# A change to a kernel

A Trainium2 kernel in raw Bass. Each change is traced through the code before it is run; then its result is given, and at the end why.

## The inputs

From the reference program:

~~~python
kernel_name = 'mk_metaformer_d1_conv_nchw96_r2_35d614'
~~~

The reference program's inputs, by name, type and shape:

~~~text
x: float32 [4, 48, 128, 128]
L0_conv_w_pc: float32 [12, 12, 3, 3]
L0_conv_w_in: float32 [254, 48, 1, 1]
L0_conv_fft_w: float32 [254, 1, 1, 8, 5]
L0_conv_w_out: float32 [48, 127, 1, 1]
L0_ffn_W1: float32 [192, 48]
L0_ffn_b1: float32 [192]
L0_ffn_W2: float32 [48, 192]
L0_ffn_b2: float32 [48]
~~~

## The kernel

This version passes the check below. Parts that the changes do not touch are left out, as marked.

~~~python
from contextlib import ExitStack
import numpy as np
import concourse.bass as bass
from concourse import mybir
F32 = mybir.dt.float32
F16 = mybir.dt.float16
F8 = mybir.dt.float8e5
ALU = mybir.AluOpType
ACT = mybir.ActivationFunctionType
AX_X = mybir.AxisListType.X
BATCH, CH, H, W = 4, 48, 128, 128
CC = CH // 4
HID2 = 2 * int(CH * 2.66)
HID = HID2 // 2
FF = 4 * CH
PATCH = 8
NF = PATCH * PATCH
PX = 128
TW = 2 * PATCH
PAIRS = W // TW
BAND = PATCH * W
SPI = H // (2 * PATCH)
STEPS = BATCH * SPI
HALF = 64
SPAN = HALF + CH
PW = W + 2
PR = H + 2
PLANE = BATCH * PR * PW
SROW = 2 * PATCH
CG = SROW // 2
SCALE = 1024.0
FSCALE = 0.125
REST = CH - CC
KC = CH + CC
KSPAN = HALF + KC
def transform_constants():
# ... lines 37 to 39 left out
    rows, norms, pick = [], [], []
# ... lines 41 to 43 left out
    def weight(u, v):
        g = np.zeros((8, 5))
        g[u, v] += 0.5 if v in (0, 4) else 1.0
        if v in (0, 4):
            g[-u % 8, v] += 0.5
        return g.ravel()
# ... lines 50 to 52 left out
        for wave in (cos8, sin8):
            rows.append(wave[(u * r + v * c) % 8]); norms.append(32.0); pick.append(weight(u, v))
    basis = np.stack(rows)
    fwd = np.zeros((8, 2, 8, 2, NF))
    inv = np.zeros((2, NF, 8, 2, 8))
    for p in range(2):
        fwd[:, p, :, p] = basis.transpose(1, 2, 0) * FSCALE
        inv[p, :, :, p] = basis / np.array(norms)[:, None, None] / (SCALE * FSCALE)
    sel = np.concatenate([np.stack(pick)] * 2).T
    f32 = lambda a: np.ascontiguousarray(a, np.float32)
    return f32(fwd.reshape(PX, 2 * NF)), f32(inv.reshape(2 * NF, PX)), f32(sel), np.eye(128, dtype=np.float32)
def metaformer_kernel(nc, x, w_pc, w_in, fft_w, w_out, w1, b1, w2, b2, fwd_d, inv_d, sel_d, eye_d, out):
    with ExitStack() as ctx:
        def sb(name, shape, dt=F32):
            return ctx.enter_context(nc.sbuf_tensor(name, shape, dt))
        def sem(name):
            return ctx.enter_context(nc.semaphore(name))
        eye = sb("eye", [128, 128])
        fwd = sb("fwd", [PX, 2 * NF])
        inv = sb("inv", [2 * NF, PX])
        sel = sb("sel", [40, 2 * NF])
        raw_in = sb("raw_in", [HID, 2, KC])
        raw_fft = sb("raw_fft", [HID, 2, 40])
# ... lines 76 to 86 left out
        wout = sb("wout", [HID, HALF])
# ... lines 88 to 90 left out
        l2 = sb("l2", [128, 3, 128], F8)
        neg_half = sb("neg_half", [128, 2 * PAIRS])
        zero_row = sb("zero_row", [96, PW], F16)
        xin = sb("xin", [128, 2, BAND])
        xord = sb("xord", [128, BAND])
        xres = sb("xres", [128, 2, BAND])
# ... lines 97 to 100 left out
        rm = sb("rm", [128, 2, 2, PAIRS])
        rm_t = sb("rm_t", [32, 128])
        zpix = sb("zpix", [128, 2, PAIRS, 128])
# ... lines 104 to 108 left out
        colt = sb("colt", [9 * CC, 2, 2, PAIRS, PX], F16)
        zh = sb("zh", [128, PAIRS, 128], F16)
        zl = sb("zl", [128, PAIRS, 128], F16)
        gmix = sb("gmix", [128, 2, 4, 256])
        gact = sb("gact", [HID, 2, 512])
        hbuf = sb("hbuf", [HID, 2, 2, 4, PX])
        tch = sb("tch", [128, 4, PAIRS, PX])
# ... lines 116 to 122 left out
        hid8 = sb("hid8", [128, 6, 512], F8)
        y16 = sb("y16", [SPAN, PAIRS, PX], F16)
        ob = sb("ob", [SPAN, BAND])
        bank = [ctx.enter_context(nc.psum_tensor(f"misc{i}", [128, 512], F32)) for i in range(4)]
        mixp = [ctx.enter_context(nc.psum_tensor(f"mixp{i}", [128, 512], F32)) for i in range(2)]
        inva = ctx.enter_context(nc.psum_tensor("inva", [128, 512], F32))
        invb = ctx.enter_context(nc.psum_tensor("invb", [128, 512], F32))
        rm_d = nc.dram_tensor("rm_scratch", [2, 2, SROW, W], F32).ap()
        cz_d = nc.dram_tensor("cz_scratch", [2, CC, BATCH * PR, PW], F16).ap()
        eye_in = sem("eye_in")
# ... lines 133 to 145 left out
        coef_done = sem("coef_done")
        mix_done = sem("mix_done")
        inv_done = sem("inv_done")
        proj_done = sem("proj_done")
        rmT_done = sem("rmT_done")
# ... lines 151 to 154 left out
        xord_ready = sem("xord_ready")
        xpix_ready = sem("xpix_ready")
        conv_read = sem("conv_read")
        hi_ready = sem("hi_ready")
        gelu_ready = sem("gelu_ready")
        rmT_ready = sem("rmT_ready")
        tpix_ready = sem("tpix_ready")
# ... lines 162 to 164 left out
        y16_ready = sem("y16_ready")
# ... lines 166 to 175 left out
        lo_ready = sem("lo_ready")
# ... lines 177 to 188 left out
        mr_half = sem("mr_half")
# ... lines 190 to 200 left out
        def upto(count, most=None):
            if not isinstance(count, int):
                return count
            return max(count if most is None else min(count, most), 0)
        FIRST, LAST = 8, STEPS - 4
        TOTAL = STEPS + 6
        UNROLL = 4
        def live(t, behind):
            u, c = t
            return (not isinstance(u, int)) or 0 <= c - behind < STEPS
        def at(t, behind):
            u, c = t
            return c - behind if isinstance(u, int) else UNROLL * u + (c - behind)
        def nth(t, behind):
            u, c = t
            return (c - behind) // 2 if isinstance(u, int) else UNROLL // 2 * u + (c - behind) // 2
        def ring(t, behind, size=2):
            return (t[1] - behind) % size
        def run(eng, step, setup=None, first=None):
            for t in range(FIRST):
                if t == first:
                    setup()
                step((0, t))
            with eng.Fori(0, (LAST - FIRST) // UNROLL) as u:
                for c in range(UNROLL):
                    step((u, FIRST + c))
            for t in range(LAST, TOTAL):
                step((0, t))
        def image(n):
            return n // SPI
        halves = lambda t: t.rearrange("p i (j c) -> p (i j) c", j=2)
        tiles = lambda t: t.rearrange("p (r i w) -> p i r w", r=PATCH, w=TW)
        by_step = lambda d: d.rearrange("b c (s j r) w -> b s j c (r w)", s=SPI, j=2)
        xv, ov = by_step(x), by_step(out)
        x_rows = x.rearrange("b c (s g q) w -> b s c g (q w)", s=SPI, g=CG)
        def rows16(n):
            return n * SROW + image(n) * 2
        @block.sync
        def _(sp):
            def load_x(t, behind):
                n = at(t, behind)
                for j in range(2):
                    sp.dma_start(xin[HALF * j:HALF * j + CH, ring(t, behind), :],
                                 xv[image(n), n % SPI, j]).then_inc(x_in[ring(t, behind)], 16)
            def load_cx(t, behind):
                n = at(t, behind)
                sp.dma_start(cx[:], x_rows[image(n), n % SPI, 0:CC]).then_inc(cx_in, 16)
            def load_res(t, behind):
                n = at(t, behind)
                for j in range(2):
                    sp.dma_start(xres[HALF * j:HALF * j + CH, ring(t, behind), :],
                                 xv[image(n), n % SPI, j]).then_inc(xres_in[ring(t, behind)], 16)
            sp.dma_start(eye[:], eye_d).then_inc(eye_in, 16)
            sp.wait_ge(x_zeroed, 1)
            load_x((0, 0), 0)
# ... lines 256 to 283 left out
            def step(t):
                a, n, m, k, l = (at(t, d) for d in (0, 3, 4, 5, 6))
                if live(t, -1):
                    sp.wait_ge(xord_ready, upto(a))
                    sp.sem_inc(sp_held, 1)
                    load_x(t, -1)
                if live(t, 3):
                    sp.wait_ge(tch_ready, upto(2 * (n - 1)))
                    sp.sem_inc(sp_held, 1)
                    load_res(t, 3)
                if live(t, 0) and not (isinstance(a, int) and a == 0):
                    sp.wait_ge(cmul, upto(a))
                    sp.sem_inc(sp_held, 1)
                    load_cx(t, 0)
                if live(t, 1):
                    sp.wait_ge(cz_ready, upto(a))
                    sp.sem_inc(sp_held, 1)
                    for part in range(2):
                        dst = cz_d[part, :, bass.ds(rows16(at(t, 1)) + 1, SROW), :]
                        sp.dma_start(dst.rearrange("c (g q) w -> c g (q w)", g=CG),
                                     cz16[:, part].rearrange("p q w -> p (q w)")).then_inc(cz_out, 16)
                if live(t, 2):
                    c = at(t, 2)
                    sp.wait_ge(cz_out, upto(32 * (c + 2), 32 * STEPS))
                    sp.sem_inc(sp_held, 1)
                    sp.wait_ge(colt_ready, upto(4 * c))
                    sp.sem_inc(sp_held, 1)
                    for part in range(2):
                        for dx in range(3):
                            src = bass.AP(cz_d.tensor, part * CC * PLANE + rows16(c) * PW + dx,
                                          [[PLANE, CC], [PW, 3], [1, SROW * PW - 2]])
                            sp.dma_start(im2col[dx * 3 * CC:(dx + 1) * 3 * CC, part, 0:SROW * PW - 2], src)\
                              .then_inc(col_in, 16)
                if live(t, 6):
                    sp.wait_ge(out_ready, upto(l + 1))
                    sp.sem_inc(sp_held, 1)
                    for j in range(2):
                        sp.dma_start(ov[image(l), l % SPI, j], ob[HALF * j:HALF * j + CH, :])\
                          .then_inc(out_stored, 16)
                if isinstance(t[0], int) and t[1] == 0:
                    setup()
                if live(t, 0):
                    sp.wait_ge(rmT_ready, upto(a + 1))
                    for kind in range(2):
                        for j in range(2):
                            q = (kind * 2 + j) * PAIRS
                            dst = rm_d[ring(t, 0), kind, j * PATCH:(j + 1) * PATCH]
                            sp.dma_start(dst.rearrange("r (i w) -> i r w", w=TW),
                                         rm_t[q:q + PAIRS, :].rearrange("i (r w) -> i r w", w=TW))\
                              .then_inc(rm_out, 16)
                    sp.wait_ge(rm_out, upto(64 * (a + 1)))
                    sp.wait_ge(csub, upto(a))
                    sp.sem_inc(sp_held, 1)
                    for kind in range(2):
                        src = rm_d[ring(t, 0), kind].rearrange("(g q) w -> g (q w)", g=CG)
                        sp.dma_start(crm[:, kind, :], src.unsqueeze(0).to_broadcast([CC, CG, 2 * W]))\
                          .then_inc(rm_in, 16)
# ... lines 341 to 345 left out
        def _(pe):
            def setup():
                pe.wait_ge(const_in, 16 * (9 + 3 + 5))
                for g in range(2):
                    pe.transpose(inva[0:KC, g * HID:(g + 1) * HID], raw_in[:, g, :], eye[0:HID, 0:HID])
                    pe.transpose(inva[0:40, HID2 + g * HID:HID2 + (g + 1) * HID], raw_fft[:, g, :], eye[0:HID, 0:HID])
                pe.transpose(invb[0:HID, 0:CH], raw_out[:], eye[0:CH, 0:CH])
                for g in range(2):
                    pe.transpose(invb[0:CH, 64 + g * 96:64 + (g + 1) * 96], raw_w1[:, g, :], eye[0:96, 0:96])
                pe.transpose(mixp[0][0:128, 0:CH], raw_w2[:, 0:128], eye[0:CH, 0:CH])
                pe.transpose(mixp[0][0:64, 64:64 + CH], raw_w2[:, 128:FF], eye[0:CH, 0:CH]).then_inc(wT, 1)
                pe.wait_ge(wT_out, 1)
                pe.matmul(mixp[1][:, 0:HID2], sel[:], wt32[:], start=True, stop=True).then_inc(wT, 1)
            def mix(t, s):
                n = at(t, 3)
                if s == 0:
                    pe.wait_ge(lo_ready, upto(2 * n + 2))
                pe.wait_ge(gmix_ready, upto(8 * n + 2 * s))
                for e in range(2):
                    for zpart, wpart in ((zh, 0), (zl, 0), (zh, 1), (zl, 1)):
                        for q in range(2):
                            r0 = HALF * q
                            mm = pe.matmul(mixp[q][:, e * HID2:(e + 1) * HID2],
                                           zpart[r0:r0 + KC, 2 * s + e, :], win[r0:r0 + KC, wpart, :],
                                           start=(e == 0 and zpart is zh and wpart == 0),
                                           stop=(zpart is zl and wpart == 1), skip_group_check=True)
                            if e == 1 and zpart is zl and wpart == 1:
                                mm.then_inc(mix_done, 1)
            def inverse(t, behind, s):
                n = at(t, behind)
                pe.wait_ge(gmix_ready, upto(8 * n + 2 * s + 2))
                pe.wait_ge(gelu_ready, upto(4 * n + s))
                for q in range(4):
                    mm = pe.matmul(inva[0:HID, q * PX:(q + 1) * PX], gmix[:, s % 2, q, 0:HID], inv[:],
                                   start=True, stop=True, skip_group_check=True)
                mm.then_inc(inv_done, 1)
                pe.wait_ge(h_ready, upto(4 * n + s))
                for q in range(4):
                    mm = pe.matmul(invb[0:HID, q * PX:(q + 1) * PX], gmix[:, s % 2, q, HID:HID2], inv[:],
                                   start=True, stop=True, skip_group_check=True)
                mm.then_inc(inv_done, 1)
            def project(t, half, dst):
                m = at(t, 4)
                pe.wait_ge(h_ready, upto(4 * m + 2 * half + 2))
                for j in range(2):
                    mm = pe.matmul(dst[HALF * j:HALF * j + HALF, :], wout[:], hbuf[:, half, j, :, :],
                                   start=True, stop=True, skip_group_check=True)
                mm.then_inc(proj_done, 1)
            def hidden(t, c, g, dst):
                pe.sem_inc(pe_held, 1)
                pe.matmul(dst[:], l1[0:SPAN, g, :], q8[:, 4 * c:4 * c + 4, :], start=True, stop=True,
                          skip_group_check=True).then_inc(hid_done, 1)
            def step(t):
                a, n, m, k, l = (at(t, d) for d in (0, 3, 4, 5, 6))
                peeled = isinstance(t[0], int)
                if peeled:
                    before = lambda behind: min(t[1] - behind, STEPS)
                    pe.wait_ge(xpix_ready, upto(2 * before(0)))
                    pe.wait_ge(rmT_ready, upto(before(0)))
                    pe.wait_ge(conv_read, upto(before(3)))
                    pe.wait_ge(lo_ready, upto(2 * before(3)))
                    pe.wait_ge(tpix_ready, upto(2 * before(4)))
                    pe.wait_ge(tch_ready, upto(2 * before(4)))
                    pe.wait_ge(q8_ready, upto(2 * before(5)))
                    pe.wait_ge(hid16_ready, upto(6 * before(5)))
                    pe.wait_ge(y16_ready, upto(2 * before(6)))
                if live(t, 0):
                    if not peeled:
# ... lines 414 to 417 left out
                    for i in range(PAIRS):
                        mm = pe.transpose(bank[i // 4][:, (i % 4) * 128:(i % 4) * 128 + SPAN],
                                          xord[0:SPAN, i * PX:(i + 1) * PX], eye[0:SPAN, 0:SPAN])
                        if i % 4 == 3:
                            mm.then_inc(xT_done, 1)
                if live(t, 3):
                    if not peeled:
# ... lines 425 to 428 left out
                    for i in range(PAIRS):
                        for j in range(2):
                            q = (i * 2 + j) * 2 * CC
                            for part in range(2):
                                mm = pe.matmul(bank[2][:, q:q + 2 * CC], colt[:, part, j, i, :],
                                               wpc[:].rearrange("p a c -> p (a c)"),
                                               start=(i == 0 and j == 0 and part == 0), stop=(part == 1),
                                               skip_group_check=True)
                    mm.then_inc(conv_done, 1)
                if live(t, 3):
                    if not peeled:
                        pe.wait_ge(rmT_ready, upto(a))
                    pe.wait_ge(xpix_ready, upto(2 * a + 1, 2 * STEPS))
                    pe.wait_ge(conv_read, upto(n + 1))
                    pe.wait_ge(zpix_ready, upto(n + 1))
                    for i in range(PAIRS):
                        mm = pe.matmul(bank[(3, 0)[i // 4]][0:KSPAN, (i % 4) * PX:(i % 4 + 1) * PX],
                                       zpix[:, ring(t, 3), i, 0:KSPAN], fwd[:], start=True, stop=True,
                                       skip_group_check=True)
                        if i % 4 == 3:
                            mm.then_inc(coef_done, 1)
                if live(t, 4):
                    inverse(t, 4, 3)
                if live(t, 6):
# ... lines 453 to 456 left out
                    for c in range(2):
                        for g in range(2):
                            r0 = HALF * g
                            pe.matmul(bank[1 + c][r0:r0 + HALF, :], l2[:, g, r0:r0 + HALF], hid8[:, 3 * c + g, :],
                                      start=True, stop=False, skip_group_check=True)
                    for c in range(2):
                        mm = pe.matmul(bank[1 + c][:], l2[:, 2, :], hid8[:, 3 * c + 2, :],
                                       start=False, stop=True, skip_group_check=True)
                        mm.then_inc(y_done, 1)
                if live(t, 4):
                    pe.wait_ge(lo_ready, upto(2 * n + 1, 2 * STEPS))
                    project(t, 0, bank[3])
                if live(t, 3):
                    mix(t, 0)
                if live(t, 5):
                    pe.wait_ge(qpix_ready, upto(k + 1))
                    pe.wait_ge(lo_ready, upto(2 * n + 2, 2 * STEPS))
                    if peeled:
                        pe.wait_ge(xpix_ready, upto(2 * a + 2, 2 * STEPS))
                    pe.wait_ge(y16_ready, upto(2 * l + 1))
                    for i in range(PAIRS):
                        mm = pe.transpose(bank[i // 4][0:SPAN, (i % 4) * PX:(i % 4 + 1) * PX],
                                          qpix[:, i, 0:SPAN], eye[:])
                        if i % 4 == 3:
                            mm.then_inc(qT_done, 1)
                if live(t, 3):
                    mix(t, 1)
                if live(t, 4):
                    pe.wait_ge(y16_ready, upto(2 * l + 2))
                    project(t, 1, bank[2])
                if live(t, 5):
                    pe.wait_ge(tch_ready, upto(2 * m + 1, 2 * STEPS))
# ... lines 489 to 494 left out
                if live(t, 4):
                    pe.wait_ge(hid16_ready, upto(6 * k + 1))
                    pe.wait_ge(tch_ready, upto(2 * m + 2))
                    for i in range(PAIRS):
                        mm = pe.transpose(bank[2 + i // 4][:, (i % 4) * 128:(i % 4) * 128 + SPAN],
                                          tch[0:SPAN, ring(t, 4, 4), i, :], eye[0:SPAN, 0:SPAN])
                        if i % 4 == 3:
                            mm.then_inc(tT_done, 1)
                if live(t, 3):
                    mix(t, 2)
                if live(t, 5):
# ... lines 506 to 509 left out
                    if peeled:
                        pe.wait_ge(y16_ready, upto(2 * l + 2))
                    pe.wait_ge(tpix_ready, upto(2 * m + 1, 2 * STEPS))
                    hidden(t, 1, 2, bank[2])
                if live(t, 3):
                    inverse(t, 3, 1)
                if live(t, 0):
                    pe.wait_ge(mr_ready, upto(a + 1))
                    pe.wait_ge(mr_half, upto(a + 1))
                    if peeled:
                        pe.wait_ge(lo_ready, upto(2 * n + 2))
                    pe.wait_ge(tpix_ready, upto(2 * m + 2))
                    pe.transpose(bank[3][0:32, 0:128], rm[:].rearrange("p a j i -> p (a j i)"), eye[:])\
# ... lines 523 to 529 left out
        def _(act):
            def gelu(t, behind, s):
                n = at(t, behind)
                act.wait_ge(inv_done, upto(8 * n + 2 * s + 1))
                act.wait_ge(h_ready, upto(4 * n + s - 1))
                act.activation(gact[:, s % 2], inva[0:HID, :], ACT.Gelu).then_inc(gelu_ready, 1)
            def accumulators(t, c, banks):
                k = at(t, 5)
                for g in range(3):
                    act.wait_ge(hid_done, upto(6 * k + 3 * c + g + 1))
                    act.wait_ge(hid8_ready, upto(6 * (k - 1) + 3 * c + g + 1))
                    act.activation(hid16[:, 3 * c + g, :], bank[banks[g]][:], ACT.Copy).then_inc(hid16_ready, 1)
            def activations(k, c, groups):
                for g in groups:
                    act.wait_ge(relu_ready, upto(6 * k + 3 * c + g + 1))
                    if c == 0 and g == 0:
                        act.wait_ge(y_done, upto(2 * k))
                    act.sem_inc(act_held, 1)
                    act.activation(hid8[:, 3 * c + g, :], hid16[:, 3 * c + g, :], ACT.Copy, saturate=False)\
                       .then_inc(hid8_ready, 1)
            def order_x(t, behind):
                a = at(t, behind)
                act.wait_ge(x_in[ring(t, behind)], upto(32 * (nth(t, behind) + 1)))
                act.wait_ge(xT_done, upto(2 * a))
                act.activation(xord[:].rearrange("p (i r w) -> p i r w", r=PATCH, w=TW),
                                tiles(xin[:, ring(t, behind), :]), ACT.Copy).then_inc(xord_ready, 1)
            order_x((0, 0), 0)
            def step(t):
                a, n, m, k, l = (at(t, d) for d in (0, 3, 4, 5, 6))
                if live(t, 0):
                    for q in range(2):
# ... lines 561 to 565 left out
                        src = bank[q][:].rearrange("p (i c) -> p i c", c=128)[:, :, 0:SPAN]
                        act.activation(xpix[:, 4 * q:4 * q + 4, 0:SPAN], src, ACT.Copy).then_inc(xpix_ready, 1)
                if live(t, 6):
                    activations(l, 1, range(1))
                if live(t, 3):
                    act.wait_ge(conv_done, upto(n + 1))
                    dst = halves(zpix[:, ring(t, 3)])[:, :, 0:2 * CC]
                    act.activation(dst, bank[2][:, 0:4 * PAIRS * CC].rearrange("p (q c) -> p q c", c=2 * CC),
                                   ACT.Copy, scale=1.0 / SCALE).then_inc(conv_read, 1)
                if live(t, 6):
                    activations(l, 1, range(1, 3))
                if live(t, 3):
                    act.wait_ge(mix_done, upto(8 * n))
                    for q in range(2):
                        act.wait_ge(coef_done, upto(2 * n + q + 1))
                        act.activation(zh[0:KSPAN, 4 * q:4 * q + 4, :].rearrange("p i c -> p (i c)"),
                                       bank[(3, 0)[q]][0:KSPAN, :], ACT.Copy).then_inc(hi_ready, 1)
                if live(t, 4):
                    gelu(t, 4, 3)
                if live(t, 6):
                    act.wait_ge(out_ready, upto(l))
                    for q in range(2):
                        act.wait_ge(y_done, upto(2 * l + q + 1))
                        act.activation(y16[:, 4 * q:4 * q + 4, :].rearrange("p i c -> p (i c)"),
                                       bank[1 + q][0:SPAN, :], ACT.Copy).then_inc(y16_ready, 1)
                if live(t, -1):
                    order_x(t, -1)
                if live(t, 5):
# ... lines 594 to 604 left out
                if live(t, 4):
                    for q in range(2):
# ... lines 607 to 611 left out
                        src = bank[2 + q][:].rearrange("p (i c) -> p i c", c=128)[:, :, 0:SPAN]
                        act.activation(tpix[:, 4 * q:4 * q + 4, 0:SPAN], src, ACT.Copy).then_inc(tpix_ready, 1)
                if live(t, 5):
                    accumulators(t, 1, (0, 1, 2))
                if live(t, 3):
                    gelu(t, 3, 1)
                if live(t, 0):
                    act.wait_ge(rmT_done, upto(a + 1))
                    act.wait_ge(rm_out, upto(64 * a))
                    act.activation(rm_t[:], bank[3][0:32, 0:128], ACT.Copy).then_inc(rmT_ready, 1)
                if live(t, 5):
                    activations(k, 0, range(3))
                if live(t, 3):
                    gelu(t, 3, 2)
            def setup():
                act.wait_ge(zeroed, 1)
            run(act, step, setup, 1)
        @block.vector
        def _(dve):
            dve.memset(neg_half[:], -0.5).then_inc(set_dve, 1)
            dve.memset(rm[:], 0.0).then_inc(set_dve, 1)
            dve.memset(xin[:, 0, :], 0.0).then_inc(set_dve, 1)
            dve.memset(xin[:, 1, :], 0.0).then_inc(set_dve, 1)
            dve.wait_ge(set_dve, 4)
            dve.sem_inc(x_zeroed, 1)
# ... lines 637 to 643 left out
            def setup():
# ... lines 645 to 650 left out
                for j in range(2):
                    p0 = HALF * j
                    dve.tensor_copy(l1[p0:p0 + CH, j, :], invb[0:CH, 64:64 + 128], saturate=False).then_inc(set_dve, 1)
                    dve.tensor_copy(l1[p0:p0 + CH, 2, p0:p0 + HALF], invb[0:CH, 64 + 128:64 + FF], saturate=False)\
                       .then_inc(set_dve, 1)
                    dve.tensor_copy(l2[:, j, p0:p0 + CH], mixp[0][:, 0:CH], saturate=False).then_inc(set_dve, 1)
                    dve.tensor_copy(l2[p0:p0 + HALF, 2, p0:p0 + CH], mixp[0][0:HALF, 64:64 + CH], saturate=False)\
                       .then_inc(set_dve, 1)
                dve.wait_ge(wT, 2)
                for e in range(2):
                    dve.tensor_copy(freq_w[:, e, :], mixp[1][:, 0:HID2]).then_inc(set_dve, 1)
                dve.wait_ge(set_dve, 14 + 14)
                dve.tensor_copy(bq[:], b8[:]).then_inc(set_dve, 1)
# ... lines 664 to 666 left out
                dve.wait_ge(set_dve, 14 + 18)
                dve.tensor_tensor(win[0:KC, 1, :], win32[:], win[0:KC, 0, :], ALU.subtract).then_inc(set_dve, 1)
                dve.tensor_tensor(wpc[:, 1, :], pc32[:], wpc[:, 0, :], ALU.subtract).then_inc(set_dve, 1)
                dve.wait_ge(set_dve, 14 + 20)
                dve.tensor_copy(win[HALF:HALF + KC, 1, :], win[0:KC, 1, :]).then_inc(set_done, 1)
                dve.wait_ge(set_done, 1)
            def order_columns(t, j):
                c = at(t, 2)
                dve.wait_ge(col_in, upto(96 * (c + 1)))
                dve.wait_ge(conv_done, upto(c))
                for part in range(2):
                    rows = im2col[:, part, :].rearrange("p (r w) -> p r w", w=PW)
                    src = rows[:, j * PATCH:(j + 1) * PATCH, 0:W].rearrange("p r (i w) -> p i r w", w=TW)
                    dve.tensor_copy(colt[:, part, j].rearrange("p i (r w) -> p i r w", w=TW), src)\
                       .then_inc(colt_ready, 1)
            def low_parts(t, q):
                n = at(t, 3)
                dve.wait_ge(hi_ready, upto(2 * n + q + 1))
                dve.tensor_tensor(zl[0:KSPAN, 4 * q:4 * q + 4, :].rearrange("p i c -> p (i c)"),
                                  bank[(3, 0)[q]][0:KSPAN, :],
                                  zh[0:KSPAN, 4 * q:4 * q + 4, :].rearrange("p i c -> p (i c)"),
                                  ALU.subtract).then_inc(lo_ready, 1)
            def weigh(t, s):
                n = at(t, 3)
                dve.wait_ge(inv_done, upto(8 * n + 2 * s - 2))
                for q in range(2):
                    dve.wait_ge(mix_done, upto(8 * n + 2 * s + q + 1))
                    dve.tensor_tensor(gmix[:, s % 2, 2 * q:2 * q + 2, 0:HID2],
                                      mixp[q][:, 0:2 * HID2].rearrange("p (e c) -> p e c", e=2),
                                      freq_w[:], ALU.mult).then_inc(gmix_ready, 1)
            def gate(t, behind, s):
                n = at(t, behind)
                dve.wait_ge(gelu_ready, upto(4 * n + s + 1))
                dve.wait_ge(inv_done, upto(8 * n + 2 * s + 2))
                dve.wait_ge(proj_done, upto(2 * n + s // 2 - 1))
                e = s % 2
                dve.tensor_tensor(hbuf[:, s // 2, :, 2 * e:2 * e + 2, :],
                                  gact[:, s % 2].rearrange("p (j i c) -> p j i c", j=2, i=2),
                                  invb[0:HID, :].rearrange("p (j i c) -> p j i c", j=2, i=2),
                                  ALU.mult).then_inc(h_ready, 1)
            def residual(t, half):
                m = at(t, 4)
                dve.wait_ge(proj_done, upto(2 * m + half + 1))
                dve.wait_ge(xres_in[ring(t, 4)], upto(32 * (nth(t, 4) + 1)))
                dve.wait_ge(out_ready, upto(m - 3))
                split = lambda b: b.rearrange("p (i r w) -> p i r w", i=4, w=TW)
                dst = tch[:, ring(t, 4, 4), 4 * half:4 * half + 4, :].rearrange("p i x -> p (i x)")
                dve.tensor_tensor(split(dst), split(bank[(3, 2)[half]][:]),
                                  tiles(xres[:, ring(t, 4), :])[:, 4 * half:4 * half + 4],
                                  ALU.add).then_inc(tch_ready, 1)
            def relu(t, c):
                k = at(t, 5)
                for g, size in ((0, 2), (2, 1)):
                    dve.wait_ge(hid16_ready, upto(6 * k + 3 * c + g + size))
                    buf = hid16[:, 3 * c + g:3 * c + g + size, :]
                    dve.tensor_scalar(buf, buf, bq[:, g // 2:g // 2 + 1], 0.0, ALU.add, ALU.max)\
                       .then_inc(relu_ready, size)
            def step(t):
                a, n, m, k, l = (at(t, d) for d in (0, 3, 4, 5, 6))
                st1 = st1s[:, ring(t, 0)]
                if live(t, 0):
# ... lines 728 to 730 left out
                    dve.wait_ge(xpix_ready, upto(2 * a + 2))
                    dve.tensor_reduce(st1[:, 0, :], halves(xpix)[:, :, 0:CH], AX_X, ALU.add).then_inc(sum1, 1)
                if live(t, 5):
                    dve.wait_ge(tcen_ready, upto(k + 1))
# ... lines 735 to 815 left out
        def _(pool):
            def convolved_channels(t):
# ... lines 818 to 822 left out
                pool.wait_ge(cmul, upto(z + 1))
                pool.tensor_tensor(cz[:], cz[:], crm[:, 1], ALU.subtract).then_inc(csub, 1)
                pool.wait_ge(csub, upto(z + 1))
                pool.wait_ge(cz_out, upto(32 * z))
# ... lines 827 to 831 left out
            def step(t):
                a, n, m, k, l = (at(t, d) for d in (0, 3, 4, 5, 6))
                filling = isinstance(t[0], int) and t[1] < 3
                if live(t, 0):
                    pool.wait_ge(xpix_ready, upto(2 * a + 2))
                    pool.wait_ge(stat1, upto(4 * a))
                    xs = halves(xpix)[:, :, 0:CH]
                    pool.tensor_tensor(xsq[:], xs, xs, ALU.mult).then_inc(xsq_ready, 1)
                if not filling and live(t, 1):
                    convolved_channels(t)
                if live(t, 6):
                    pool.wait_ge(yb_ready, upto(l + 1))
                    pool.wait_ge(out_stored, upto(32 * l))
                    pool.tensor_tensor(tiles(ob[:]),
                                       tch[0:SPAN, ring(t, 6, 4)].rearrange("p i (r w) -> p i r w", w=TW),
                                       y16[:].rearrange("p i (r w) -> p i r w", w=TW), ALU.add)\
                        .then_inc(out_ready, 1)
                if live(t, 0):
                    st1 = st1s[:, ring(t, 0)]
                    pool.wait_ge(zpix_ready, upto(a - 1))
                    pool.wait_ge(stat1, upto(4 * a + 4))
                    pool.tensor_tensor(st1[:, 6, :], st1[:, 5, :], neg_half[:], ALU.pow).then_inc(pow1, 1)
                    pool.wait_ge(pow1, upto(a + 1))
                    pool.wait_ge(rmT_done, upto(a))
                    pool.sem_inc(pool_held, 1)
                    pool.tensor_copy(rm[:, 0], st1[:, 6, :].rearrange("p (i j) -> p j i", j=2))\
                        .then_inc(mr_half, 1)
                if filling and live(t, 1):
                    convolved_channels(t)
                if live(t, 0):
                    pool.wait_ge(mean1, upto(a + 1))
                    pool.wait_ge(zpix_ready, upto(a - 1))
                    mean = st1[:, 2, :].unsqueeze(2).to_broadcast([128, 2 * PAIRS, REST])
                    pool.tensor_tensor(xcen[:, ring(t, 0)], halves(xpix)[:, :, CC:CH], mean, ALU.subtract)\
                        .then_inc(xcen_ready, 1)
                if live(t, 4):
                    pool.wait_ge(tpix_ready, upto(2 * m + 2))
                    pool.wait_ge(stat2, upto(4 * m))
                    ts = halves(tpix)[:, :, 0:CH]
                    pool.tensor_tensor(tsq[:], ts, ts, ALU.mult).then_inc(tsq_ready, 1)
                    pool.wait_ge(mean2, upto(m + 1))
                    pool.wait_ge(qpix_ready, upto(m))
                    mean = st2[:, 2, :].unsqueeze(2).to_broadcast([128, 2 * PAIRS, CH])
                    pool.tensor_tensor(tcen[:], halves(tpix)[:, :, 0:CH], mean, ALU.subtract)\
                        .then_inc(tcen_ready, 1)
                if live(t, 1):
                    z = at(t, 1)
                    pool.wait_ge(xcen_ready, upto(z + 1))
                    pool.wait_ge(pow1, upto(z + 1))
                    pool.wait_ge(coef_done, upto(2 * (z - 2) + 2))
                    rstd = st1s[:, ring(t, 1), 6, :].unsqueeze(2).to_broadcast([128, 2 * PAIRS, REST])
                    pool.tensor_tensor(halves(zpix[:, ring(t, 1)])[:, :, 2 * CC:KC], xcen[:, ring(t, 1)], rstd, ALU.mult)\
                       .then_inc(zpix_ready, 1)
                if live(t, 4):
                    pool.wait_ge(stat2, upto(4 * m + 4))
                    pool.tensor_tensor(st2[:, 6, :], st2[:, 5, :], neg_half[:], ALU.pow).then_inc(pow2, 1)
            pool.wait_ge(x_zeroed, 1)
            def setup():
                pool.wait_ge(zeroed, 1)
            run(pool, step, setup, 1)
_INS = ['x', 'L0_conv_w_pc', 'L0_conv_w_in', 'L0_conv_fft_w', 'L0_conv_w_out',
        'L0_ffn_W1', 'L0_ffn_b1', 'L0_ffn_W2', 'L0_ffn_b2']
def kernel(**inputs):
# ... lines 895 to 902 left out
    for name, a in named:
        arrays[f"in_{name}_dram"] = a
        args.append(nc.dram_tensor(f"in_{name}_dram", a.shape, _mybir.dt.from_np(a.dtype), kind="ExternalInput").ap())
    args.append(nc.dram_tensor("out_0_dram", (BATCH, CH, H, W), F32, kind="ExternalOutput").ap())
# ... lines 907 to 910 left out
~~~

## The check

Each version is built for the chip and then run in the instruction-level simulator with its race detector on. The run must end, and the outputs must be finite and agree with the reference within bounds. A version can fail by a data race, a semaphore race, a deadlock, NaN or inf, wrong values, a read of memory that it has not written, or a refusal by the build. The simulator fills memory that was never written with NaN and refuses most reads of bytes that still belong to an earlier tile.

## Change 1, to the kernel above

~~~diff
--- before.py
+++ after.py
@@ -53,14 +53,11 @@
         for wave in (cos8, sin8):
             rows.append(wave[(u * r + v * c) % 8]); norms.append(32.0); pick.append(weight(u, v))
     basis = np.stack(rows)
-    fwd = np.zeros((8, 2, 8, 2, NF))
-    inv = np.zeros((2, NF, 8, 2, 8))
-    for p in range(2):
-        fwd[:, p, :, p] = basis.transpose(1, 2, 0) * FSCALE
-        inv[p, :, :, p] = basis / np.array(norms)[:, None, None] / (SCALE * FSCALE)
+    fwd = np.stack([basis.transpose(1, 2, 0) * FSCALE] * 2)
+    inv = np.stack([basis / np.array(norms)[:, None, None] / (SCALE * FSCALE)] * 2)
     sel = np.concatenate([np.stack(pick)] * 2).T
     f32 = lambda a: np.ascontiguousarray(a, np.float32)
-    return f32(fwd.reshape(PX, 2 * NF)), f32(inv.reshape(2 * NF, PX)), f32(sel), np.eye(128, dtype=np.float32)
+    return f32(fwd.reshape(PX, NF)), f32(inv.reshape(2 * NF, NF)), f32(sel), np.eye(128, dtype=np.float32)
 def metaformer_kernel(nc, x, w_pc, w_in, fft_w, w_out, w1, b1, w2, b2, fwd_d, inv_d, sel_d, eye_d, out):
     with ExitStack() as ctx:
         def sb(name, shape, dt=F32):
@@ -68,8 +65,8 @@
         def sem(name):
             return ctx.enter_context(nc.semaphore(name))
         eye = sb("eye", [128, 128])
-        fwd = sb("fwd", [PX, 2 * NF])
-        inv = sb("inv", [2 * NF, PX])
+        fwd = sb("fwd", [PX, NF])
+        inv = sb("inv", [2 * NF, NF])
         sel = sb("sel", [40, 2 * NF])
         raw_in = sb("raw_in", [HID, 2, KC])
         raw_fft = sb("raw_fft", [HID, 2, 40])
@@ -125,8 +122,8 @@
         ob = sb("ob", [SPAN, BAND])
         bank = [ctx.enter_context(nc.psum_tensor(f"misc{i}", [128, 512], F32)) for i in range(4)]
         mixp = [ctx.enter_context(nc.psum_tensor(f"mixp{i}", [128, 512], F32)) for i in range(2)]
-        inva = ctx.enter_context(nc.psum_tensor("inva", [128, 512], F32))
-        invb = ctx.enter_context(nc.psum_tensor("invb", [128, 512], F32))
+        invp = ctx.enter_context(nc.psum_tensor("invp", [128, 2, 512], F32))
+        inva, invb = invp[:, 0, :], invp[:, 1, :]
         rm_d = nc.dram_tensor("rm_scratch", [2, 2, SROW, W], F32).ap()
         cz_d = nc.dram_tensor("cz_scratch", [2, CC, BATCH * PR, PW], F16).ap()
         eye_in = sem("eye_in")
@@ -229,7 +226,7 @@
         def image(n):
             return n // SPI
         halves = lambda t: t.rearrange("p i (j c) -> p (i j) c", j=2)
-        tiles = lambda t: t.rearrange("p (r i w) -> p i r w", r=PATCH, w=TW)
+        patches = lambda t: t.rearrange("p (y h x) -> p h y x", y=PATCH, x=PATCH)
         by_step = lambda d: d.rearrange("b c (s j r) w -> b s j c (r w)", s=SPI, j=2)
         xv, ov = by_step(x), by_step(out)
         x_rows = x.rearrange("b c (s g q) w -> b s c g (q w)", s=SPI, g=CG)
@@ -375,20 +372,20 @@
                 n = at(t, behind)
                 pe.wait_ge(gmix_ready, upto(8 * n + 2 * s + 2))
                 pe.wait_ge(gelu_ready, upto(4 * n + s))
-                for q in range(4):
-                    mm = pe.matmul(inva[0:HID, q * PX:(q + 1) * PX], gmix[:, s % 2, q, 0:HID], inv[:],
-                                   start=True, stop=True, skip_group_check=True)
-                mm.then_inc(inv_done, 1)
                 pe.wait_ge(h_ready, upto(4 * n + s))
-                for q in range(4):
-                    mm = pe.matmul(invb[0:HID, q * PX:(q + 1) * PX], gmix[:, s % 2, q, HID:HID2], inv[:],
-                                   start=True, stop=True, skip_group_check=True)
+                for part in range(2):
+                    for q in range(4):
+                        for a in range(2):
+                            r0, c0 = HALF * a, (part * 4 + q) * NF
+                            mm = pe.matmul(invp[0:HID, a, c0:c0 + NF],
+                                           gmix[r0:r0 + HALF, s % 2, q, part * HID:(part + 1) * HID],
+                                           inv[r0:r0 + HALF, :], start=True, stop=True, skip_group_check=True)
                 mm.then_inc(inv_done, 1)
             def project(t, half, dst):
                 m = at(t, 4)
                 pe.wait_ge(h_ready, upto(4 * m + 2 * half + 2))
                 for j in range(2):
-                    mm = pe.matmul(dst[HALF * j:HALF * j + HALF, :], wout[:], hbuf[:, half, j, :, :],
+                    mm = pe.matmul(dst[HALF * j:HALF * j + HALF, :], wout[:], hbuf[:, half, :, 2 * j:2 * j + 2, :],
                                    start=True, stop=True, skip_group_check=True)
                 mm.then_inc(proj_done, 1)
             def hidden(t, c, g, dst):
@@ -442,11 +439,13 @@
                     pe.wait_ge(conv_read, upto(n + 1))
                     pe.wait_ge(zpix_ready, upto(n + 1))
                     for i in range(PAIRS):
-                        mm = pe.matmul(bank[(3, 0)[i // 4]][0:KSPAN, (i % 4) * PX:(i % 4 + 1) * PX],
-                                       zpix[:, ring(t, 3), i, 0:KSPAN], fwd[:], start=True, stop=True,
-                                       skip_group_check=True)
-                        if i % 4 == 3:
-                            mm.then_inc(coef_done, 1)
+                        for a in range(2):
+                            r0 = HALF * a
+                            mm = pe.matmul(bank[3 - a][0:KSPAN, i * NF:(i + 1) * NF],
+                                           zpix[r0:r0 + HALF, ring(t, 3), i, 0:KSPAN], fwd[r0:r0 + HALF, :],
+                                           start=True, stop=True, skip_group_check=True)
+                            if i == PAIRS - 1:
+                                mm.then_inc(coef_done, 1)
                 if live(t, 4):
                     inverse(t, 4, 3)
                 if live(t, 6):
@@ -457,10 +456,10 @@
                     for c in range(2):
                         for g in range(2):
                             r0 = HALF * g
-                            pe.matmul(bank[1 + c][r0:r0 + HALF, :], l2[:, g, r0:r0 + HALF], hid8[:, 3 * c + g, :],
+                            pe.matmul(bank[c][r0:r0 + HALF, :], l2[:, g, r0:r0 + HALF], hid8[:, 3 * c + g, :],
                                       start=True, stop=False, skip_group_check=True)
                     for c in range(2):
-                        mm = pe.matmul(bank[1 + c][:], l2[:, 2, :], hid8[:, 3 * c + 2, :],
+                        mm = pe.matmul(bank[c][:], l2[:, 2, :], hid8[:, 3 * c + 2, :],
                                        start=False, stop=True, skip_group_check=True)
                         mm.then_inc(y_done, 1)
                 if live(t, 4):
@@ -473,7 +472,7 @@
                     pe.wait_ge(lo_ready, upto(2 * n + 2, 2 * STEPS))
                     if peeled:
                         pe.wait_ge(xpix_ready, upto(2 * a + 2, 2 * STEPS))
-                    pe.wait_ge(y16_ready, upto(2 * l + 1))
+                    pe.wait_ge(y16_ready, upto(2 * l + 2))
                     for i in range(PAIRS):
                         mm = pe.transpose(bank[i // 4][0:SPAN, (i % 4) * PX:(i % 4 + 1) * PX],
                                           qpix[:, i, 0:SPAN], eye[:])
@@ -482,7 +481,6 @@
                 if live(t, 3):
                     mix(t, 1)
                 if live(t, 4):
-                    pe.wait_ge(y16_ready, upto(2 * l + 2))
                     project(t, 1, bank[2])
                 if live(t, 5):
                     pe.wait_ge(tch_ready, upto(2 * m + 1, 2 * STEPS))
@@ -530,9 +528,10 @@
         def _(act):
             def gelu(t, behind, s):
                 n = at(t, behind)
-                act.wait_ge(inv_done, upto(8 * n + 2 * s + 1))
+                act.wait_ge(inv_done, upto(4 * n + s + 1))
                 act.wait_ge(h_ready, upto(4 * n + s - 1))
-                act.activation(gact[:, s % 2], inva[0:HID, :], ACT.Gelu).then_inc(gelu_ready, 1)
+                act.activation(gact[:, s % 2].rearrange("p (q a x) -> p a q x", a=2, q=4),
+                               invp[0:HID, :, 0:256].rearrange("p a (q x) -> p a q x", q=4), ACT.Gelu).then_inc(gelu_ready, 1)
             def accumulators(t, c, banks):
                 k = at(t, 5)
                 for g in range(3):
@@ -551,8 +550,8 @@
                 a = at(t, behind)
                 act.wait_ge(x_in[ring(t, behind)], upto(32 * (nth(t, behind) + 1)))
                 act.wait_ge(xT_done, upto(2 * a))
-                act.activation(xord[:].rearrange("p (i r w) -> p i r w", r=PATCH, w=TW),
-                                tiles(xin[:, ring(t, behind), :]), ACT.Copy).then_inc(xord_ready, 1)
+                act.activation(xord[:].rearrange("p (h y x) -> p h y x", y=PATCH, x=PATCH),
+                                patches(xin[:, ring(t, behind), :]), ACT.Copy).then_inc(xord_ready, 1)
             order_x((0, 0), 0)
             def step(t):
                 a, n, m, k, l = (at(t, d) for d in (0, 3, 4, 5, 6))
@@ -578,8 +577,9 @@
                     act.wait_ge(mix_done, upto(8 * n))
                     for q in range(2):
                         act.wait_ge(coef_done, upto(2 * n + q + 1))
-                        act.activation(zh[0:KSPAN, 4 * q:4 * q + 4, :].rearrange("p i c -> p (i c)"),
-                                       bank[(3, 0)[q]][0:KSPAN, :], ACT.Copy).then_inc(hi_ready, 1)
+                        act.activation(zh[0:KSPAN, :, NF * q:NF * q + NF],
+                                       bank[3 - q][0:KSPAN, :].rearrange("p (i c) -> p i c", c=NF), ACT.Copy)\
+                           .then_inc(hi_ready, 1)
                 if live(t, 4):
                     gelu(t, 4, 3)
                 if live(t, 6):
@@ -587,7 +587,7 @@
                     for q in range(2):
                         act.wait_ge(y_done, upto(2 * l + q + 1))
                         act.activation(y16[:, 4 * q:4 * q + 4, :].rearrange("p i c -> p (i c)"),
-                                       bank[1 + q][0:SPAN, :], ACT.Copy).then_inc(y16_ready, 1)
+                                       bank[q][0:SPAN, :], ACT.Copy).then_inc(y16_ready, 1)
                 if live(t, -1):
                     order_x(t, -1)
                 if live(t, 5):
@@ -618,7 +618,8 @@
                 if live(t, 0):
                     act.wait_ge(rmT_done, upto(a + 1))
                     act.wait_ge(rm_out, upto(64 * a))
-                    act.activation(rm_t[:], bank[3][0:32, 0:128], ACT.Copy).then_inc(rmT_ready, 1)
+                    act.activation(rm_t[:].rearrange("p (y a x) -> p y a x", a=2, x=PATCH),
+                                   bank[3][0:32, 0:128].rearrange("p (a y x) -> p y a x", a=2, x=PATCH), ACT.Copy).then_inc(rmT_ready, 1)
                 if live(t, 5):
                     activations(k, 0, range(3))
                 if live(t, 3):
@@ -676,19 +677,18 @@
                 dve.wait_ge(conv_done, upto(c))
                 for part in range(2):
                     rows = im2col[:, part, :].rearrange("p (r w) -> p r w", w=PW)
-                    src = rows[:, j * PATCH:(j + 1) * PATCH, 0:W].rearrange("p r (i w) -> p i r w", w=TW)
-                    dve.tensor_copy(colt[:, part, j].rearrange("p i (r w) -> p i r w", w=TW), src)\
+                    src = rows[:, j * PATCH:(j + 1) * PATCH, 0:W].rearrange("p y (h x) -> p h y x", x=PATCH)
+                    dve.tensor_copy(colt[:, part, j].rearrange("p i (a y x) -> p (i a) y x", y=PATCH, x=PATCH), src)\
                        .then_inc(colt_ready, 1)
             def low_parts(t, q):
                 n = at(t, 3)
                 dve.wait_ge(hi_ready, upto(2 * n + q + 1))
-                dve.tensor_tensor(zl[0:KSPAN, 4 * q:4 * q + 4, :].rearrange("p i c -> p (i c)"),
-                                  bank[(3, 0)[q]][0:KSPAN, :],
-                                  zh[0:KSPAN, 4 * q:4 * q + 4, :].rearrange("p i c -> p (i c)"),
-                                  ALU.subtract).then_inc(lo_ready, 1)
+                dve.tensor_tensor(zl[0:KSPAN, :, NF * q:NF * q + NF],
+                                  bank[3 - q][0:KSPAN, :].rearrange("p (i c) -> p i c", c=NF),
+                                  zh[0:KSPAN, :, NF * q:NF * q + NF], ALU.subtract).then_inc(lo_ready, 1)
             def weigh(t, s):
                 n = at(t, 3)
-                dve.wait_ge(inv_done, upto(8 * n + 2 * s - 2))
+                dve.wait_ge(inv_done, upto(4 * n + s - 1))
                 for q in range(2):
                     dve.wait_ge(mix_done, upto(8 * n + 2 * s + q + 1))
                     dve.tensor_tensor(gmix[:, s % 2, 2 * q:2 * q + 2, 0:HID2],
@@ -697,22 +697,22 @@
             def gate(t, behind, s):
                 n = at(t, behind)
                 dve.wait_ge(gelu_ready, upto(4 * n + s + 1))
-                dve.wait_ge(inv_done, upto(8 * n + 2 * s + 2))
+                dve.wait_ge(inv_done, upto(4 * n + s + 1))
                 dve.wait_ge(proj_done, upto(2 * n + s // 2 - 1))
                 e = s % 2
-                dve.tensor_tensor(hbuf[:, s // 2, :, 2 * e:2 * e + 2, :],
-                                  gact[:, s % 2].rearrange("p (j i c) -> p j i c", j=2, i=2),
-                                  invb[0:HID, :].rearrange("p (j i c) -> p j i c", j=2, i=2),
+                dve.tensor_tensor(hbuf[:, s // 2, e].rearrange("p q (a x) -> p a q x", a=2),
+                                  gact[:, s % 2].rearrange("p (q a x) -> p a q x", a=2, q=4),
+                                  invp[0:HID, :, 256:512].rearrange("p a (q x) -> p a q x", q=4),
                                   ALU.mult).then_inc(h_ready, 1)
             def residual(t, half):
                 m = at(t, 4)
                 dve.wait_ge(proj_done, upto(2 * m + half + 1))
                 dve.wait_ge(xres_in[ring(t, 4)], upto(32 * (nth(t, 4) + 1)))
                 dve.wait_ge(out_ready, upto(m - 3))
-                split = lambda b: b.rearrange("p (i r w) -> p i r w", i=4, w=TW)
+                split = lambda b: b.rearrange("p (h y x) -> p h y x", h=8, x=PATCH)
                 dst = tch[:, ring(t, 4, 4), 4 * half:4 * half + 4, :].rearrange("p i x -> p (i x)")
                 dve.tensor_tensor(split(dst), split(bank[(3, 2)[half]][:]),
-                                  tiles(xres[:, ring(t, 4), :])[:, 4 * half:4 * half + 4],
+                                  patches(xres[:, ring(t, 4), :])[:, 8 * half:8 * half + 8],
                                   ALU.add).then_inc(tch_ready, 1)
             def relu(t, c):
                 k = at(t, 5)
@@ -842,9 +842,9 @@
                 if live(t, 6):
                     pool.wait_ge(yb_ready, upto(l + 1))
                     pool.wait_ge(out_stored, upto(32 * l))
-                    pool.tensor_tensor(tiles(ob[:]),
-                                       tch[0:SPAN, ring(t, 6, 4)].rearrange("p i (r w) -> p i r w", w=TW),
-                                       y16[:].rearrange("p i (r w) -> p i r w", w=TW), ALU.add)\
+                    pool.tensor_tensor(patches(ob[:]),
+                                       tch[0:SPAN, ring(t, 6, 4)].rearrange("p i (a y x) -> p (i a) y x", y=PATCH, x=PATCH),
+                                       y16[:].rearrange("p i (a y x) -> p (i a) y x", y=PATCH, x=PATCH), ALU.add)\
                         .then_inc(out_ready, 1)
                 if live(t, 0):
                     st1 = st1s[:, ring(t, 0)]
~~~

### Trace

1. Hunks in diff order.
 - `transform_constants`: `fwd` becomes (128, 64) and `inv` becomes (128, 64), each a basis stacked twice.
 - SBUF `fwd`, `inv`: new shapes.
 - PSUM: `inva`, `invb` become views of `invp` [128, 2, 512].
 - `tiles` is replaced by `patches`.
 - `inverse`: 16 matmuls with K=64 and one `inv_done` increment. `project`: a new `hbuf` slice.
 - Coefficients: loop `for a in range(2)`, banks 3 and 2, `coef_done`.
 - y matmuls: banks 0 and 1. qT waits `y16_ready` 2l+2, and one wait before `project(t, 1, bank[2])` goes.
 - ACT: `gelu`, `order_x`, the `zh` copies, `y16` and `rm_t` get new patterns or banks.
 - DVE: `order_columns`, `low_parts`, `weigh`, `gate`, `residual`. Pool: the `ob` add.

2. Constants. `basis.transpose(1, 2, 0)` is (8, 8, 64), stacked (2, 8, 8, 64), reshaped (128, 64). `inv` is (2, 64, 8, 8), reshaped (128, 64). Rows 64a..64a+63 serve patch a. `sel` still repeats the 64 modes twice, so `freq_w` row (a, mode) matches. Sizes agree.

3. PSUM. Four misc banks, two `mixp`, and `invp` with 4096 bytes per partition make 8 banks. Each `invp[:, a, :]` is one 2 KiB bank. A matmul output is 64 fp32 columns, inside one bank.

4. Is the pixel order consistent? `xord` is now (h y x), so a 128-pixel pair is (a y x). `colt` uses "p i (a y x)" with source "p y (h x) -> p h y x", the same order. `residual` reads 512 = 8·8·8 columns against `patches(xres)[:, 8 * half:8 * half + 8]`. `ob` is written through `patches`. The `rm_t` copy turns (a y x) into (y a x), which makes w = 8a + x, as the DMA with `w=TW` expects. All close.

5. Do different row tiles write one bank? The Trainium skill's PSUM page says two TensorE writes from different row tiles into one bank collide. Coefficients: a=0, rows 0-63, go to bank 3; a=1, rows 64-127, go to bank 2. `inverse`: a goes to `invp[0:HID, a, ...]`. Banks are disjoint per row tile. Bank 2 held the conv output, and `pe.wait_ge(conv_read, upto(n + 1))` precedes. Closed.

6. `inv_done` counts. One per s, so inverse s of step n brings 4n+s+1. `gelu` and `gate` wait 4n+s+1. `weigh` needs inverse s-2, which is 4n+s-1, and waits exactly that. For n=0, s=2 it is 1, the completion of s=0. The single increment sits on the last matmul, and the skill's TensorE page states that matmuls complete in program order. `gelu` reads columns 0:256 of both banks and `gate` columns 256:512 of both; `gate` waits `gelu_ready` 4n+s+1, and the next inverse waits `h_ready`. No ACT/DVE overlap on a bank.

7. `hbuf`. `gmix` index q is 2j+i, since `mixp[q]` fills `2 * q:2 * q + 2`. `gate` writes `hbuf[:, s // 2, e]` with that q. `project` reads `hbuf[:, half, :, 2 * j:2 * j + 2, :]`, order (e, i), so pair 2e+i. 512 columns, correct.

8. Coefficient evacuation. `coef_done` rises at i=7 for a=0 (2n+1, bank 3) and a=1 (2n+2, bank 2). `zh[0:KSPAN, :, NF * q:NF * q + NF]` takes `bank[3 - q]`; `low_parts` matches. `project(t, 0, bank[3])` waits `lo_ready` 2n+1. `project(t, 1, bank[2])` follows `mix(t, 0)`, which waits 2n+2. The removed `y16_ready` wait guarded y in bank 2, which is now in banks 0 and 1; qT waits 2l+2 for those. Counts close.

9. Names in the PE step. At its top: `a, n, m, k, l = (at(t, d) for d in (0, 3, 4, 5, 6))`. The new loop is in this same function body: `for a in range(2):` then `r0 = HALF * a`. Does any later line need the old `a`? Python leaves `a` equal to 1 after the loop. Step t=3 is the first with `live(t, 3)`, so there `a` should be 3 and is 1. (The loop in `inverse` rebinds only that function's local and is harmless.)

10. Later readers of `a` in that step:
 - `pe.wait_ge(xpix_ready, upto(2 * a + 2, 2 * STEPS))` in the peeled qT;
 - `pe.wait_ge(mr_ready, upto(a + 1))` and `pe.wait_ge(mr_half, upto(a + 1))` before `pe.transpose(bank[3][0:32, 0:128], rm[:]...)`.
 Lines 453-456 before y are left out and may use `a` too; nothing is rested on them.

11. By hand. t=0, 1, 2: no coefficients, waits 1, 2, 3, right. t=3: both waits become 2, already passed when t=2 waited for 3. Step 3's `rm` contents need 4. In the Fori body the waits are also the constant 2, where 4u+9 and its neighbours were meant. At t=31 it is 2 against 32.

12. Does another wait order the `rm` writes of step 3 before the transpose? Pool writes `rm[:, 0]` by `pool.tensor_copy(rm[:, 0], ...).then_inc(mr_half, 1)`, after `stat1` 4a+4 and `pow1`. PE at t=3 waits `xpix_ready` 7, `conv_read` 1, `zpix_ready` 1, `lo_ready` 2, `gmix_ready`, `gelu_ready`, `h_ready`; the `tpix_ready` count is 0. `zpix_ready` 1 belongs to step 0, and its Pool writer issues before step 3's copy. The mix, GELU and gate chain for n=0 names no fourth `mr_half` in the printed lines. The DVE step is mostly left out, but `mr_half` is Pool's own count, and its printed consumer on PE is this wait.

13. The reverse direction: Pool's copy waits `rmT_done` a=3, met by the transposes of steps 0 to 2. So Pool's write of `rm[:, 0]` and PE's read of all of `rm` in step 3 are both enabled with no edge between them. If PE gets there first it also transposes old statistics, which reach `rm_t` and the convolution channels. The unordered read and write come before any comparison of values.

14. Weighing. Layout, banks and counts close. The rebound `a` empties the guards on `rm` from t=3 on, and in the peeled steps also lowers the count of the `xpix_ready` wait before qT. Semaphore counts still advance, so a hang is not expected. The values could be wrong as well, but the race detector should meet the unordered `rm` accesses first. The forecast is a data race.

Verdict before the run: it fails with a data race (chance of passing: 4 in 100).

### Result

The version failed with a data race.

~~~text
RaceCondition: Single-core race (core 0)
READ(rm) without proper synchronization with prior op WRITE(rm) which is Pool instruction #34, but this READ is only synchronized with Pool instructions through #28.
Prior Instruction I-9513 :  PL TensorCopy out=[dt.float32@rm_set:[[32, 128], [1, 16]]] in=[dt.float32@st1_set+224:[[256, 128], [1, 2], [2, 8]]]  update:S[mr_half]++1
Current Instruction I-1354 :  PE Matmult wait:S[tpix_ready]>=0 out=[dt.float32@misc3_set:[[512, 32], [1, 128]]] in=[dt.float32@eye_set:[[128, 128], [1, 128]], dt.float32@rm_set:[[32, 128], [1, 32]]] start_tensor_calc=True stop_tensor_calc=True is_transpose=True tile_size=(128, 32) tile_position=(0, 0)  update:S[rmT_done]++1
~~~

## Trying a fix

Step 9 found this fault, and steps 11 to 13 its effect: the loop's `a` empties the `mr_half` guard. Pool #34 is the TensorCopy into `rm`; the PE Matmult I-1354 is the transpose into misc3, synchronized with Pool only through #28. The coefficient loop needs its own variable, which restores every later count.

~~~diff
--- before.py
+++ after.py
@@ -440,7 +440,7 @@
                     pe.wait_ge(zpix_ready, upto(n + 1))
                     for i in range(PAIRS):
-                        for a in range(2):
-                            r0 = HALF * a
-                            mm = pe.matmul(bank[3 - a][0:KSPAN, i * NF:(i + 1) * NF],
+                        for side in range(2):
+                            r0 = HALF * side
+                            mm = pe.matmul(bank[3 - side][0:KSPAN, i * NF:(i + 1) * NF],
                                            zpix[r0:r0 + HALF, ring(t, 3), i, 0:KSPAN], fwd[r0:r0 + HALF, :],
                                            start=True, stop=True, skip_group_check=True)
~~~

With `a` left at the step's own index, the transpose waits for `mr_ready` and `mr_half` of a+1, and the peeled qT for `xpix_ready` 2a+2. The coefficient matmuls keep their operands and banks. The stronger waits name counts that Pool, DVE and ACT reach from the transposes of the same step, so no cycle is expected. The remaining risk is a second fault in the moved banks, likely only where a left-out wait matters. Chance of passing: 88 in 100.

The patched version passed the check.

The run confirms that the renamed loop variable removes the race and that no second fault stops the check; the patched version was not run on a chip. The patch cures the fault and gives up nothing of the change: it adds no wait and only restores the intended counts. The forecast's account of how DVE reaches its counts rests in part on left-out lines, where `mr_ready` and `stat1` are likely raised.

## Why change 1 failed

The deciding rule is Python's scoping: a `for` loop binds its variable in the enclosing function, and the binding outlives the loop. In the passing kernel no printed line of PE's `step` rebinds `a`, so the same two waits before the transpose protected `rm`.

A chip would be exposed too: the Trainium skill's architecture page says that engines run in parallel and synchronize only through semaphores. An early PE would transpose step 2's statistics. Wrong output on a chip was not run.

The trace in hindsight. Steps 9 to 13 decided it, and they hold. The message settles the open point of step 12, where most of the DVE step is left out: no other chain orders the write before the read. The lowered count of the peeled `xpix_ready` wait before the qT transposes, in steps 10 and 14, has the same cause. At t=5 it asks for 4 instead of 12. The patched version restores the count, since `a` survives there.

To carry over. When a change adds a loop inside a step function whose semaphore counts come from unpacked names, check that the loop variable rebinds none of them, and recompute each later wait in that function for the first trip on which the loop runs.
